# A change to a kernel

A Trainium2 kernel in raw Bass. Each change is traced through the code before it is run; then its result is given, and at the end why.

## The inputs

From the reference program:

~~~python
kernel_name = 'mk_seq_preln_d2_jaxref_r8_3e2ecb'
~~~

The reference program's inputs, by name, type and shape:

~~~text
L0_attn_inputs: float32 [4, 512, 128]
L0_attn_A: float32 [128]
L0_attn_BC: float32 [128, 128]
L0_ffn_wqkv: float32 [2, 128, 1536]
L0_ffn_q_scale: float32 [2, 64]
L0_ffn_k_scale: float32 [2, 64]
L0_ffn_wo: float32 [2, 512, 128]
L0_ffn_ln_g: float32 [2, 128]
L0_ffn_ln_b: float32 [2, 128]
L0_ffn_w1: float32 [2, 128, 682]
L0_ffn_b1: float32 [2, 682]
L0_ffn_w2: float32 [2, 341, 128]
L0_ffn_b2: float32 [2, 128]
L1_attn_Wq: float32 [128, 128]
L1_attn_bq: float32 [128]
L1_attn_Wk: float32 [128, 128]
L1_attn_bk: float32 [128]
L1_attn_Wv: float32 [128, 1024]
L1_attn_bv: float32 [1024]
L1_attn_gamma: float32 [128]
L1_attn_beta: float32 [128]
L1_ffn_gate_w: float32 [128, 32]
L1_ffn_shared_gate_w: float32 [128, 256]
L1_ffn_shared_up_w: float32 [128, 256]
L1_ffn_shared_down_w: float32 [256, 128]
L1_ffn_routed_gate_w: float32 [32, 128, 256]
L1_ffn_routed_up_w: float32 [32, 128, 256]
L1_ffn_routed_down_w: float32 [32, 256, 128]
~~~

## The kernel

This version passes the check below. Parts that the changes do not touch are left out, as marked.

~~~python
import concourse.bass as bass
from concourse import mybir
from contextlib import ExitStack
FP = mybir.dt.float32
BF = mybir.dt.bfloat16
I32 = mybir.dt.int32
U32 = mybir.dt.uint32
ALU = mybir.AluOpType
ACT = mybir.ActivationFunctionType
AX = mybir.AxisListType
P = 128
BATCH, SEQ = 4, 512
TOK = BATCH * SEQ
NT = SEQ // P
TILES = TOK // P
EPS = 1e-5
BANK = 512
LAYERS, HEADS, DH, WIN = 2, 8, 64, 64
INNER = HEADS * DH
HP = HEADS // 2
BLOCKS = LAYERS * BATCH
NTILES = NT * BLOCKS
HID, HC = 341, 3
HW = -(-HID // HC)
VW = DH + 1
H1, DK = 8, 16
GRP = 8
VG = P // GRP
PARTS = 6
RUNS = ((0, 0, 0, 3), (3, 0, 1, 2), (5, 0, 2, 1))
LEAD = 22
DRAIN_MAX = 8
KS = PARTS * DK
NSH = 3
EXP, INTER = 32, 256
IC = INTER // P
PER = 4
HALF = P // PER
# ... lines 39 to 45 stand in the diff
ROW = P + 1
NEG = -1e30
def head_at(j):
    return 2 * (j % HP) + j // HP
def build(nc, A, out):
    with ExitStack() as ctx:
        def sb(name, shape, dt=FP):
            return ctx.enter_context(nc.sbuf_tensor(name, shape, dt))
        def sem(name):
            return ctx.enter_context(nc.semaphore(name))
        region_w = sb("region_w", [P, EXP * EW + 88])
        region_a, region_d = region_w[:, 0:EXP * 2 * INTER], region_w[:, EXP * 2 * INTER:]
        region_b = sb("region_b", [P, 10400])
        region_r = sb("region_r", [P, 2 * 4096])
        sizes = {"region_a": EXP * 2 * INTER, "region_d": EXP * IC * P + 88, "region_b": 10400, "region_r": 2 * 4096}
        homes = {"region_a": region_a, "region_d": region_d, "region_b": region_b, "region_r": region_r}
        used = dict.fromkeys(sizes, 0)
        def part(region, width, dt=FP):
            name = next(n for n in homes if homes[n] is region)
            at = used[name]
            used[name] = at + width
            assert used[name] <= sizes[name], (name, used[name])
            return region[:, at:at + width]
        KZW = WIN + SEQ
        kT = [part(region_a, HP * KZW).rearrange("p (h t) -> p h t", h=HP) for _ in range(2)]
        v_al = [part(region_a, NT * HEADS * VW).rearrange("p (t h d) -> p t h d", t=NT, h=HEADS) for _ in range(2)]
# ... lines 72 to 78 stand in the diff
        hnT = part(region_a, SEQ)
        wqkv = [part(region_d, 3 * INNER) for _ in range(LAYERS)]
        wo = [part(region_d, 4 * P).rearrange("p (c n) -> p c n", c=4) for _ in range(LAYERS)]
        w1 = [part(region_d, 2 * HC * HW).rearrange("p (g c n) -> p g c n", g=2, c=HC) for _ in range(LAYERS)]
        w2 = [part(region_d, HC * P).rearrange("p (c n) -> p c n", c=HC) for _ in range(LAYERS)]
        tab_c, tab_s = (part(region_d, LAYERS * NT * 2 * DH).rearrange("p (l t z d) -> p l t z d", l=LAYERS, t=NT, z=2)
                        for _ in range(2))
        v_off = [part(region_b, NT * HEADS * VW).rearrange("p (t h d) -> p t h d", t=NT, h=HEADS) for _ in range(2)]
        sdiff = [part(region_b, HEADS * P).rearrange("p (h k) -> p h k", h=HEADS) for _ in range(2)]
        act = part(region_b, HC * SEQ)[0:HW].rearrange("p (c t) -> p c t", c=HC)
        qn = [part(region_b, 2 * INNER) for _ in range(2)]
        hs = part(region_b, SEQ).rearrange("p (t n) -> p t n", t=NT)
        rot = [part(region_r, 2 * INNER) for _ in range(2)]
        rotb = [part(region_r, 2 * INNER) for _ in range(2)]
        o_sb = [part(region_r, INNER) for _ in range(2)]
        ybase = part(region_r, SEQ).rearrange("p (t c) -> p t c", t=NT)
        y_late = [part(region_r, SEQ).rearrange("p (t c) -> p t c", t=NT) for _ in range(2)]
        xr = sb("xr", [P, TILES, P])
        y = [sb(f"y{s}", [P, NT, P]) for s in range(2)] + y_late
        hT = [sb(f"hT{s}", [P, SEQ]) for s in range(2)]
        pts = [sb(f"pts{i}", [P, HEADS, P]) for i in range(2)]
        rot_b = sb("rot_b", [P, 2 * INNER])
        hT_scan = [rot_b[:, s * SEQ:(s + 1) * SEQ] for s in range(2)]
        oT = [sb(f"oT{i}", [P, 4, P]) for i in range(2)]
        warm = sb("warm", [P, 1])
        ident = sb("ident", [P, P])
        ident_b = sb("ident_b", [P, P], BF)
        down_one = sb("down_one", [P, P])
        carry = sb("carry", [P, P])
        mask_b = sb("mask_b", [P, 2, P], BF)
        a_col = sb("a_col", [P, 1])
        bc_w = sb("bc_w", [P, P])
        ln_gb = sb("ln_gb", [P, LAYERS, 2])
        b1 = sb("b1", [HW, LAYERS, 2, HC])
        b2 = sb("b2", [P, LAYERS, P])
        stats = [sb(f"stats{i}", [P, NT, 6]) for i in range(2)]
        mv = [sb(f"mv{i}", [P, NT, 2]) for i in range(2)]
        rstd = [sb(f"rstd{i}", [P, NT]) for i in range(2)]
        ssum = sb("ssum", [P, 2 * HEADS])
        ssum_c = [sb(f"ssum_c{i}", [P, 2 * HEADS]) for i in range(2)]
        nbias = [sb(f"nbias{i}", [P, NT]) for i in range(2)]
        zero4 = sb("zero4", [P, NT])
        var_eps = [sb(f"var_eps{i}", [P, NT]) for i in range(2)]
        eps = sb("eps", [P, NT])
        neg_half = sb("neg_half", [P, 2 * HEADS])
        rnorm = sb("rnorm", [P, 2 * HEADS])
        smx = [sb(f"smx{i}", [P, HEADS]) for i in range(2)]
        orec = [sb(f"orec{i}", [P, 2, 4]) for i in range(2)]
        V1_AT = 28 * 2 * INTER
        def stack(region, at):
            return region[:, at:at + H1 * SEQ // 2].bitcast(BF).rearrange("p (h t) -> p h t", h=H1)
        half_st = H1 * SEQ // 2
# ... lines 131 to 137 left out
        z1, xn1 = y[0], [hT[0], region_r[:, 0:SEQ], hT[0], hT[0]]
        qk_late = [pts[0][:, i * 4:(i + 1) * 4, :].rearrange("p h q -> p (h q)") for i in range(2)]
        qk_f = [[rot_b[:, i * SEQ:(i + 1) * SEQ] for i in range(2)]] + [qk_late] * (BATCH - 1)
# ... lines 141 to 157 left out
        parts_dram = nc.dram_tensor("parts_dram", (2, 3, P, SEQ), BF).ap()
        wx = region_w[:, 0:EXP * EW].rearrange("p (e n) -> p e n", e=EXP)
        rows_m = region_b[:, half_st:half_st + TILES * ROW].rearrange("p (t c) -> p t c", t=TILES)
        h_m, row_id = rows_m[:, :, 0:P], rows_m[:, :, P:ROW].bitcast(U32)
# ... lines 162 to 171 left out
        rows_in = [pts[1][:, i, :] for i in range(AHEAD)]
# ... lines 173 to 176 left out
        ys = [region_r[:, 7424 + i * P:7424 + (i + 1) * P] for i in range(AHEAD)]
        warm2 = hT[1][:, 448:449]
        row_ids = region_r[:, 1536:1536 + PAIRS].bitcast(U32)
        rmax, rev2, esc, score, slot_f = (region_r[:, 1568 + i * TILES:1568 + (i + 1) * TILES] for i in range(5))
        slot_i = region_r[:, 1648:1664].bitcast(U32)
        exp_of = region_r[0:1, 1856:1856 + PER * PAIRS].bitcast(I32)
# ... lines 183 to 193 left out
        xs_dram = nc.dram_tensor("xs_dram", (SLOT_ROWS, ROW), FP).ap()
# ... lines 195 to 201 left out
        S = {n: sem(n) for n in (
# ... lines 203 to 207 left out
            "hnT_mm", "hnT_sb", "up_mm", "gelued", "acted", "down_mm", "y_out", "stored")}
        x_in = [sem(f"x_in{b}") for b in range(BATCH)]
        v_off_in = [sem(f"v_off_in{t}") for t in range(NT)]
        T = {n: sem("l1_" + n) for n in (
            "w_in", "wv_in", "wv", "q_bias", "vv", "ones_row", "zero", "ones", "xn_mm", "xn_sb", "qk_mm", "v_mm", "v_sb", "part", "rest", "parts", "stored",
# ... lines 213 to 215 left out
        M = {n: sem("moe_" + n) for n in (
            "zeros", "zeroed", "w_x", "w_in", "w_gate", "lg_used", "tri", "hT_mm", "hT_sb", "logits", "step", "rmax", "esc", "hot", "ranked",
            "row_mm", "rank_read", "slots", "counted", "scaled", "up_mm", "silu", "acted", "down_mm", "x4s", "scattered",
            "w_one", "w_two", "ids_in", "xT_mm", "xT_sb", "gu_mm", "r_silu", "r_act", "actT_mm", "actT_sb", "y_mm", "y_sb")}
        xs_in = [sem(f"moe_xs_in{i}") for i in range(AHEAD)]
        ys_out = [sem(f"moe_ys_out{i}") for i in range(AHEAD)]
        block = ctx.enter_context(nc.Block())
        def l1_steps():
# ... lines 224 to 249 left out
            yield from (("s_up", 0, 0), ("end", last, 0), ("silu", 0, 0), ("rstat", last, 0), ("scatter", 1, 0), ("scatter", 2, 0),
# ... lines 251 to 254 left out
                        ("s_up", 3, 0), ("silu", 3, 0), ("gate", 2, 1), ("add", 0, 0), ("add", 1, 0), ("row", 0, 0),
                        ("s_up", 3, 1), ("silu", 3, 1), ("gate", 3, 0), ("s_down", 2, 0), ("copies", 0, 0), ("gate", 3, 1),
                        ("s_down", 3, 0), ("copies", 1, 0), ("add", 2, 0), ("copies", 2, 0), ("add", 3, 0))
# ... lines 258 to 264 left out
        def layer_steps():
# ... lines 266 to 278 left out
            for i in range(NTILES):
# ... lines 280 to 312 left out
                if t == 3:
                    yield from of(BLOCKS, ("base", k))
# ... lines 315 to 347 left out
            yield from (("base", b), ("up", m - 3))
# ... lines 349 to 393 left out
        def turned(n, half):
# ... lines 395 to 397 left out
            return dst, src, tab_s[:, k // BATCH, t, :, half * 32:half * 32 + 32].unsqueeze(2).to_broadcast([P, 2, HEADS, 32])
# ... lines 399 to 401 left out
        def _(sp):
            def x_load(b):
                sp.dma_start(xr[:, b * NT:(b + 1) * NT, :], A["x"][b * SEQ:(b + 1) * SEQ, :].rearrange("(t p) c -> p t c", p=P))\
# ... lines 405 to 433 left out
                need(sp, v_off_in[t], 16 * (2 if t else 1) * k)
                if t:
                    sp.dma_start(v_off[p][0:WIN, t], v_al[p][WIN:P, t - 1]).then_inc(v_off_in[t], 16)
                sp.dma_start(v_off[p][WIN:P, t], v_al[p][0:WIN, t]).then_inc(v_off_in[t], 16)
            chunks = [2 * c for c in (5, 6, 7, 8, 11, 12, 13, 14, 15, 0, 3, 4, 1, 2, 10, 9)]
            def l1(what, b, i):
                g = 16 * b + i
                if what == "wv":
                    sp.wait_ge(S["rotated"], NTILES)
                    sp.dma_start(wv_raw, A["wv"]).then_inc(T["wv_in"], 16)
                    sp.dma_start(bv_raw, A["bv"].partition_broadcast(P)).then_inc(T["wv_in"], 16)
                if what == "probs" and g == 48:
                    sp.wait_ge(T["f_mm"], 48)
                    for dst, src in ((consts, A["consts"]), (tri_f, A["tri"]), (sg, A["sg"]), (su, A["su"]),
                                     (sd, A["sd"].rearrange("(c p) n -> p c n", p=P))):
                        sp.dma_start(dst, src).then_inc(M["w_in"], 16)
                if what == "probs" and i in (0, 3, 6, 13):
                    e0 = chunks.pop(0)
                    need(sp, T["ex"], g)
                    if e0 == 20:
                        sp.wait_ge(T["v_sb"], BATCH)
                    if e0 == 18:
                        sp.wait_ge(T["pv"], 8 * (BATCH - 1))
                    sp.dma_start(wx[:, e0:e0 + 2, :], A["wx"][:, e0:e0 + 2, :]).then_inc(M["w_x"], 16)
                if what == "split":
                    if b:
                        sp.wait_ge(st_in[b - 1], 16 * 2 * len(RUNS))
                    for z in range(2):
                        sp.wait_ge(T["parts"], 2 * b + z + 1)
                        sp.dma_start(parts_dram[z, :, :, :].rearrange("r p t -> p r t"), qk_parts[b][z]).then_inc(T["stored"], 16)
                if what == "load":
                    sp.wait_ge(T["stored"], 32 * (b + 1))
                    if b < 2:
                        sp.wait_ge(S["o_mm"], NTILES - (0 if b else NT))
                    if b == 2:
                        sp.wait_ge(T["v_mm"], b)
                    for row, at_q, at_k, n in RUNS:
                        for z, (st, at) in enumerate(((qst, at_q), (kst, at_k))):
                            sp.dma_start(st[b][row * DK:(row + n) * DK, :, :],
                                         parts_dram[z, at:at + n, :, :].rearrange("r (d h) t -> (r d) h t", h=H1))\
                              .then_inc(st_in[b], 16)
                if what == "shift":
                    sp.wait_ge(T["ms_sb"], b + 1)
                    for j in range(NSH):
                        sp.dma_start(qst[b][KS + j:KS + j + 1, :, :].rearrange("p h (q t) -> p (h q) t", q=NT),
                                     shift_p[:, j, :]).then_inc(sh_in[b], 16)
            for what, n in layer_steps():
                if what == "l1":
                    l1(*n)
                if what == "v":
# ... lines 484 to 492 stand in the diff
            for k in range(BATCH):
                rows = kst[k][KS:KS + NSH, :, :].rearrange("p h (n t) -> p (h n) t", t=P)
                sp.dma_start(rows, ones_row.unsqueeze(1).to_broadcast([NSH, H1 * NT, P])).then_inc(T["ones"], 16)
            sp.dma_start(gate_w, A["gate"]).then_inc(M["w_gate"], 16)
            sp.wait_ge(M["zeroed"], 16)
            for what, b, i in l1_steps():
                l1(what, b, i)
            sp.wait_ge(M["scattered"], 16 * TILES)
            for r in range(AHEAD):
                sp.dma_start(rows_in[r], xs_dram[r * P:(r + 1) * P, 0:P]).then_inc(xs_in[r], 16)
            sp.dma_start(row_ids, xs_dram[:, P:ROW].bitcast(U32).rearrange("(j p) c -> p (j c)", p=P),
                         allow_slow_non_contiguous=True).then_inc(M["ids_in"], 16)
            for b in range(BATCH):
                sp.wait_ge(M["x4s"], b + 1)
                rows = out[b * SEQ:(b + 1) * SEQ, :].rearrange("(t p) c -> p t c", p=P)
                sp.dma_start(rows, xr[:, b * NT:(b + 1) * NT, :]).then_inc(S["stored"], 16)
            for j in range(PAIRS - AHEAD):
                sp.wait_ge(M["xT_mm"], j + 1)
                sp.dma_start(rows_in[j % AHEAD], xs_dram[(j + AHEAD) * P:(j + AHEAD + 1) * P, 0:P]).then_inc(xs_in[j % AHEAD], 16)
            for r in range(AHEAD):
                sp.wait_ge(ys_out[r], 16 * (PAIRS // AHEAD))
        @block.gpsimd
        def _(pool):
            g = nc.gpsimd
            g.memset(ident[:, :], 0.0).then_inc(S["idn"], 1)
            pool.wait_ge(S["idn"], 1)
            g.affine_select(out=ident[:, :], in_=ident[:, :], compare_op=ALU.not_equal, fill=1.0,
                            base=0, pattern=[[-1, P]], channel_multiplier=1).then_inc(S["idn"], 1)
            g.memset(eps[:, :], EPS).then_inc(S["idn"], 1)
            g.memset(neg_half[:, :], -0.5).then_inc(S["idn"], 1)
            pool.wait_ge(S["idn"], 4)
            def power(m):
                pool.wait_ge(S["ln_mv"], m + 1)
                g.tensor_tensor(var_eps[m % 2][:, :], mv[m % 2][:, :, 1], eps[:, 0:NT], ALU.add).then_inc(S["ln_eps"], 1)
                pool.wait_ge(S["ln_eps"], m + 1)
                g.tensor_tensor(rstd[m % 2][:, :], var_eps[m % 2][:, :], neg_half[:, 0:NT], ALU.pow)\
                 .then_inc(S["ln_rstd"], 1)
            def shift_of(m):
                i = by_act.index(m)
                pool.wait_ge(S["ln_rstd"], m + 1)
                if i == 0:
                    g.memset(zero4[:, :], 0.0).then_inc(S["ln_neg"], 1)
                    pool.wait_ge(S["ln_neg"], 1)
                g.tensor_tensor(nbias[m % 2][:, :], mv[m % 2][:, :, 0], rstd[m % 2][:, :], ALU.mult).then_inc(S["ln_neg"], 1)
                pool.wait_ge(S["ln_neg"], 2 * i + 2)
                g.tensor_tensor(nbias[m % 2][:, :], zero4[:, :], nbias[m % 2][:, :], ALU.subtract).then_inc(S["ln_neg"], 1)
            def constants():
                g.memset(down_one[:, :], 0.0).then_inc(S["idn"], 1)
                g.memset(carry[:, :], 0.0).then_inc(S["idn"], 1)
                pool.wait_ge(S["idn"], 6)
                g.affine_select(out=down_one[:, :], in_=down_one[:, :], compare_op=ALU.not_equal, fill=1.0,
                                base=1, pattern=[[-1, P]], channel_multiplier=1).then_inc(S["idn"], 1)
                g.affine_select(out=carry[:, :], in_=carry[:, :], compare_op=ALU.not_equal, fill=1.0,
                                base=1 - P, pattern=[[-1, P]], channel_multiplier=1).then_inc(S["idn"], 1)
                for p in range(2):
                    g.memset(kT[p][:, :, 0:WIN], 0.0).then_inc(S["zero_p"], 1)
                    g.memset(v_off[p][0:WIN, 0, :, :], 0.0).then_inc(S["zero_p"], 1)
# ... lines 550 to 556 stand in the diff
                g.tensor_tensor(rnorm[:, :], ssum_c[n % 2][:, :], neg_half[:, :], ALU.pow).then_inc(S["rnormed"], 1)
            def rotate(n):
                pool.wait_ge(S["normed"], n + 1)
                need(pool, S["rotated"], n - 1)
                for half in range(2):
                    dst, src, tab = turned(n, half)
                    g.tensor_tensor(dst, src, tab, ALU.mult).then_inc(S["rot_bb"], 1)
            def base(k):
                l, s = divmod(k, BATCH)
                pool.wait_ge(S["y_att"], k + 1)
                need(pool, S["y_out"], k)
                pool.wait_ge(S["par_in"], 3 * 16)
                bb = b2[:, l, :].unsqueeze(1).to_broadcast([P, NT, P])
                last = g.tensor_tensor(ybase[:, :, :], y[s][:, :, :], bb, ALU.add)
                if l == LAYERS - 1:
                    last.then_inc(S["based_y"], 1)
                    pool.wait_ge(S["based_y"], s + 1)
                    last = g.tensor_tensor(ybase[:, :, :], ybase[:, :, :], xr[:, s * NT:(s + 1) * NT, :], ALU.add)
                last.then_inc(S["based"], 1)
            def l1(what, b, i):
                if what == "stat":
                    n = ln_no["stat", b]
                    pool.wait_ge(S["ln_mv"], n + 1)
                    g.tensor_tensor(var_eps[n % 2][:, :], mv[n % 2][:, :, 1], eps[:, 0:NT], ALU.add).then_inc(T["vv"], 1)
                    pool.wait_ge(T["vv"], 2 * b + 1)
                    g.tensor_tensor(var_eps[n % 2][:, :], var_eps[n % 2][:, :], eps[:, 0:NT], ALU.mult).then_inc(T["vv"], 1)
                    pool.wait_ge(T["vv"], 2 * b + 2)
                    g.tensor_tensor(var_eps[n % 2][:, :], var_eps[n % 2][:, :], mv[n % 2][:, :, 1], ALU.add).then_inc(S["ln_eps"], 1)
                    pool.wait_ge(S["ln_eps"], n + 1)
                    g.tensor_tensor(rstd[n % 2][:, :], var_eps[n % 2][:, :], neg_half[:, 0:NT], ALU.pow).then_inc(S["ln_rstd"], 1)
                if what == "zero":
                    if b == 0:
                        pool.wait_ge(S["v_mm"], NTILES)
                        g.memset(ones_row, 1.0).then_inc(T["ones_row"], 1)
                        pool.wait_ge(S["o_mm"], NTILES)
                    if b == 1:
                        pool.wait_ge(T["part"], 4)
                    if b == 2:
                        pool.wait_ge(S["y_out"], BLOCKS)
                        pool.wait_ge(M["zeroed"], 16)
                    g.memset(z_pad(v1[b]), 0.0).then_inc(T["zero"], 1)
                    pool.wait_ge(T["zero"], 2 * b + 1)
                    g.memset(v1[b][:, :, :, VG:VG + 1], 1.0).then_inc(T["zero"], 1)
                if what == "split":
                    for z in range(2):
                        pool.wait_ge(T["part"], 4 * b + z + 1)
                        g.tensor_tensor(qk_f[b][z], qk_f[b][z], part_of(b, z, 0), ALU.subtract).then_inc(T["rest"], 1)
                    for z in range(2):
                        pool.wait_ge(T["part"], 4 * b + z + 3)
                        g.tensor_tensor(part_of(b, z, 2), qk_f[b][z], part_of(b, z, 1), ALU.subtract).then_inc(T["parts"], 1)
                if what == "rstat":
                    power(ln_no["rstat", b])
                if what == "scatter":
                    pool.wait_ge(M["zeroed"], 16)
                    pool.wait_ge(M["slots"], 2 if b == BATCH - 1 else 1)
                    pool.wait_ge(M["scaled"], b + 1)
                    for t in range(b * NT, (b + 1) * NT):
                        g.indirect_dma_start(out=xs_dram[:, :], out_offset=bass.IndirectOffsetOnAxis(ap=slot_i[:, t:t + 1], axis=0),
                                             in_=rows_m[:, t, :], in_offset=None).then_inc(M["scattered"], 16)
            for what, n in layer_steps():
                if what == "l1":
                    l1(*n)
                if what in ("fstat", "nstat"):
                    power(ln_no[what, n])
                    if ln_no[what, n] in by_act:
                        shift_of(ln_no[what, n])
                if (what, n) == ("fstat", 1):
                    constants()
                if what == "ff_rstd":
                    power(ln_no["ff_stats", n])
                if what == "ssq":
                    inverse_lengths(n)
                if what == "rot" and n >= DVE_TURNS:
                    rotate(n)
                if what == "base":
                    base(n)
            l1("zero", 2, 0)
# ... lines 634 to 645 stand in the diff
            act_ = nc.scalar.activation
            def load_table(function):
                need(a, S["warm"], loads[0])
                act_(warm[:, :], ones_f[:, 0:1], function).then_inc(S["warm"], 1)
                loads[0] += 1
            loads = [0]
            a.wait_ge(S["ones_f"], 1)
            load_table(ACT.Exp)
            def stream_low(k):
                a.wait_ge(S["yT_mm"], k + 1)
                need(a, S["v_mm"], NT * (k - 1))
                act_(hT[k % 2][0:64, :], ps[0:64, 2 * BANK:3 * BANK], ACT.Copy).then_inc(S["hT_lo"], 1)
            def norm_apply(m, b):
                i = by_act.index(m)
                a.wait_ge(S["ln_neg"], 2 * i + 3)
                for t in range(NT):
                    last = act_(y[b][:, t, :], xr[:, b * NT + t, :], ACT.Identity, scale=rstd[m % 2][:, t:t + 1],
                                bias=nbias[m % 2][:, t:t + 1])
                last.then_inc(S["ln_act"], 1)
            def squares(n):
                a.wait_ge(S["qk_mm"], n + 1)
                need(a, S["ssq"], n)
                act_(sq, bank(qk_bank(n), of=2), ACT.Square).then_inc(S["squared"], 1)
            def values_sb(n):
                k, t = divmod(n, NT)
                a.wait_ge(S["v_mm"], n + 1)
                need(a, S["o_mm"], n - 2 * NT + 1)
                if n == 0:
                    a.wait_ge(S["zero_p"], 6)
                if n >= 2 * NT:
                    a.wait_ge(v_off_in[t], 16 * (2 if t else 1) * (k - 1))
                act_(v_al[k % 2][:, t, :, 0:DH], bank(2).rearrange("p (h d) -> p h d", h=HEADS), ACT.Copy)\
                    .then_inc(S["v_sb"], 1)
            def heads_sb(n):
                k, t = divmod(n, NT)
                a.wait_ge(S["qkT_mm"], n + 1)
                need(a, S["s_mm"], n - 2 * NT + 2)
                act_(qT[k % 2][:, :, t * P:(t + 1) * P], bank(6).rearrange("p (h t) -> p h t", h=HP), ACT.Copy)\
                    .then_inc(S["qT_sb"], 1)
                act_(kT[k % 2][:, :, WIN + t * P:WIN + (t + 1) * P], bank(7).rearrange("p (h t) -> p h t", h=HP), ACT.Copy)\
                    .then_inc(S["kT_sb"], 1)
            def exponentials(n):
                need(a, S["o_mm"], n - 1)
                for z in range(2):
                    a.wait_ge(S["pT_mm"], 2 * n + z + 1)
                    act_(pts[n % 2][:, z * HP:(z + 1) * HP, :].rearrange("p h q -> p (h q)"), bank(6 + z), ACT.Exp)\
                        .then_inc(S["exped"], 1)
            def outputs_sb(n):
                a.wait_ge(S["oT_mm"], n + 1)
                need(a, S["wo_mm"], n - 1)
                act_(oT[n % 2].rearrange("p c t -> p (c t)"), bank(2), ACT.Copy).then_inc(S["oT_sb"], 1)
            def shifted_sb(k):
                a.wait_ge(S["hs_mm"], k + 1)
                need(a, S["hnT_mm"], k)
                act_(hs[:, :, 64:P], bank(2)[:, 0:SEQ // 2].rearrange("p (t c) -> p t c", t=NT), ACT.Copy)\
# ... lines 701 to 723 left out
            def l1(what, b, i):
# ... lines 725 to 733 left out
                if what == "qk":
                    if b == 1:
                        a.wait_ge(S["o_mm"], NTILES)
                    if b > 1:
                        a.wait_ge(T["parts"], 2 * b)
                        a.wait_ge(T["stored"], 32 * b)
# ... lines 740 to 752 left out
                if what == "probs":
                    a.wait_ge(T["f_mm"], 16 * b + i + 1)
                    if (b, i) == (0, 0):
                        a.wait_ge(S["y_out"], BLOCKS)
                        a.wait_ge(T["stored"], 32)
# ... lines 758 to 773 left out
                if what == "copies":
                    if b == 0:
                        a.wait_ge(M["slots"], 3)
                        a.wait_ge(M["w_x"], 16 * 16)
                    weights_two(b, expert_two(b))
                if what == "rpre":
                    a.wait_ge(M["hT_mm"], b + 1)
                    act_(hT_m[:, b * SEQ:(b + 1) * SEQ], bank(l1_bank[what, b, i]), ACT.Copy).then_inc(M["hT_sb"], 1)
# ... lines 782 to 833 left out
            for j in range(PAIRS):
                if j + 3 < PAIRS:
                    weights_two(j + 3, e)
                if j + 4 < PAIRS:
                    e = expert_two(j + 4)
                if j + 2 < PAIRS:
                    gate_sb(j + 2)
                if j + 3 < PAIRS:
                    tokens_sb(j + 3)
                if j + 1 < PAIRS:
                    back_sb(j + 1)
        @block.vector
        def _(v):
# ... lines 847 to 870 left out
            def scan(b):
# ... lines 872 to 874 left out
                d.tensor_tensor_scan(hT_scan[b % 2], a_col[:, 0:1].to_broadcast([P, SEQ]), bank(scan_bank(b)), 0.0,
                                     ALU.mult, ALU.add).then_inc(S["scanned"], 1)
            def recurrence_out(b):
                v.wait_ge(S["bc_mm"], b + 1)
                d.tensor_tensor(x_of(b), x_of(b), bank(out_bank(b)).rearrange("p (t c) -> p t c", t=NT),
                                ALU.add).then_inc(S["x1"], 1)
            def tables():
# ... lines 882 to 884 left out
                for l in range(LAYERS):
                    for z in range(2):
                        d.tensor_tensor(tab_c[:, l, :, z, :], base_c[:, :, z, :],
                                        scales[:, l, 0, z, :].unsqueeze(1).to_broadcast([P, NT, DH]), ALU.mult)
                        d.tensor_tensor(tab_s[:, l, :, z, :], base_s[:, :, z, :],
                                        scales[:, l, 1, z, :].unsqueeze(1).to_broadcast([P, NT, DH]), ALU.mult)
# ... lines 891 to 893 left out
            def stream_high(k):
                v.wait_ge(S["yT_mm"], k + 1)
                need(v, S["v_mm"], NT * (k - 1))
                d.tensor_copy(hT[k % 2][64:P, 1:SEQ], ps[64:P, 2 * BANK:3 * BANK - 1]).then_inc(S["hT_hi"], 1)
            def squares_sum(n):
                v.wait_ge(S["squared"], n + 1)
                need(v, S["ssq_c"], n)
                d.tensor_reduce(ssum[:, :], sq.rearrange("p (h d) -> p h d", d=DH), AX.X, ALU.add).then_inc(S["ssq"], 1)
# ... lines 902 to 904 left out
            def normalise(n):
                v.wait_ge(S["rnormed"], n + 1)
                need(v, S["rot_bb"], 2 * n - 2)
                d.tensor_tensor(qn[n % 2].rearrange("p (h d) -> p h d", d=DH),
                                bank(qk_bank(n), of=2).rearrange("p (h d) -> p h d", d=DH),
                                rnorm[:, :].unsqueeze(2).to_broadcast([P, 2 * HEADS, DH]), ALU.mult)\
                 .then_inc(S["normed"], 1)
            def scale_cos(n):
# ... lines 913 to 915 left out
                d.tensor_tensor(rot[n % 2].rearrange("p (z h d) -> p z h d", z=2, h=HEADS),
                                qn[n % 2].rearrange("p (z h d) -> p z h d", z=2, h=HEADS),
                                tab_c[:, k // BATCH, t, :, :].unsqueeze(2).to_broadcast([P, 2, HEADS, DH]), ALU.mult)\
                 .then_inc(S["rot_a"], 1)
            def rotate(n):
                v.wait_ge(S["rot_a"], n + 1)
                v.wait_ge(S["rot_bb"], 2 * n + 2)
                d.tensor_tensor(rot[n % 2], rot[n % 2], rotb[n % 2], ALU.add).then_inc(S["rotated"], 1)
            def scores_out(n):
# ... lines 925 to 929 left out
                d.tensor_tensor(sdiff[n % 2], sc, smx[n % 2][:, :].unsqueeze(2).to_broadcast([P, HEADS, P]),
                                ALU.subtract).then_inc(S["diffed"], 1)
            def o_out(n):
# ... lines 933 to 938 left out
                d.tensor_tensor(o_sb[n % 2].rearrange("p (b h d) -> p b h d", b=2, h=4), ob[:, :, :, 0:DH],
                                orec[n % 2][:, :, :].unsqueeze(3).to_broadcast([P, 2, 4, DH]), ALU.mult)\
                 .then_inc(S["o_norm"], 1)
            def y_att(k):
                ys = y[k % BATCH]
                v.wait_ge(S["wo_mm"], NT * (k + 1))
                d.tensor_tensor(ys[:, :, :], ys[:, :, :], bank(3).rearrange("p (t c) -> p t c", t=NT),
                                ALU.add).then_inc(S["y_att"], 1)
                v.wait_ge(S["y_att"], k + 1)
                need(v, S["hnT_mm"], k)
                d.tensor_copy(hs[:, :, 0:64], ys[:, :, 0:64]).then_inc(S["hs_lo"], 1)
            def gated_l0(m):
# ... lines 951 to 953 left out
                d.scalar_tensor_tensor(out=act[:, c, :], in0=ps[0:HW, up_bank(m) * BANK:(up_bank(m) + 1) * BANK],
                                       scalar=b1[:, l, 0, c:c + 1], in1=gel, op0=ALU.add,
                                       op1=ALU.mult).then_inc(S["acted"], 1)
            def y_out(k):
# ... lines 958 to 961 left out
                d.tensor_tensor(dst, ybase[:, :, :], bank(down_bank(k)).rearrange("p (t c) -> p t c", t=NT),
                                ALU.add).then_inc(S["y_out"], 1)
# ... lines 964 to 968 left out
            def choose(b, at):
# ... lines 970 to 980 left out
                d.tensor_tensor(te(m1[:, 0:n]), lg, top.unsqueeze(2).to_broadcast([P, NT, EXP]), ALU.is_equal)\
                 .then_inc(M["lg_used"], 1)
                v.wait_ge(M["lg_used"], b + 1)
                link(d.tensor_tensor(te(m2[:, 0:n]), te(m1[:, 0:n]),
                                     consts[:, 0:EXP].unsqueeze(1).to_broadcast([P, NT, EXP]), ALU.mult))
                link(d.tensor_reduce(rev2[:, tiles], te(m2[:, 0:n]), AX.X, ALU.max))
                d.tensor_tensor(hot[:, tiles, :], te(m2[:, 0:n]), rev2[:, tiles].unsqueeze(2).to_broadcast([P, NT, EXP]),
                                ALU.is_equal).then_inc(M["hot"], 1)
                v.wait_ge(M["hot"], b + 1)
            def scale_rows(b):
# ... lines 991 to 993 left out
                link(d.tensor_scalar(sc, esc[:, tiles], 1.0, None, ALU.add))
                link(d.reciprocal(sc, sc))
                v.wait_ge(M["hT_mm"], b + 1)
                d.tensor_copy(row_id[:, tiles, :], consts[:, P + b * NT:P + (b + 1) * NT].unsqueeze(2))
                d.tensor_tensor(h_m[:, tiles, :], h_m[:, tiles, :], sc.unsqueeze(2).to_broadcast([P, NT, P]), ALU.mult)\
                 .then_inc(M["scaled"], 1)
            def whole(dst):
                link(d.tensor_scalar(dst, dst, ROUNDER, None, ALU.add))
                link(d.tensor_scalar(dst, dst, -ROUNDER, None, ALU.add))
            def per_tile(dst, cnt):
                link(d.tensor_scalar(dst, cnt, (HALF - 1) / 2, 1.0 / HALF, ALU.add, ALU.mult))
            def te(x):
                return x.rearrange("p (t e) -> p t e", e=EXP)
            def each(x, n):
                return x.unsqueeze(1).to_broadcast([P, n, EXP])
            def slots_a(at):
# ... lines 1010 to 1013 left out
                link(d.tensor_tensor_scan(incl_a, ones_f[:, :], tiles_a, 0.0, ALU.mult, ALU.add))
# ... lines 1015 to 1019 left out
                link(d.tensor_tensor(te(m1[:, 0:n * EXP]), te(m1[:, 0:n * EXP]), each(first_a, n), ALU.add))
                link(d.tensor_tensor(te(m2[:, 0:n * EXP]), te(m1[:, 0:n * EXP]), hot[:, 0:n, :], ALU.mult))
                link(d.tensor_reduce(slot_f[:, 0:n], te(m2[:, 0:n * EXP]), AX.X, ALU.add))
                d.tensor_copy(slot_i[:, 0:n], slot_f[:, 0:n]).then_inc(M["slots"], 1)
# ... lines 1024 to 1026 left out
                link(d.tensor_reduce(count_a, at_most_a, AX.X, ALU.add))
                link(d.tensor_tensor(count_a, count_a, over_a, ALU.subtract))
            def slots_b(at):
# ... lines 1030 to 1034 left out
                link(d.tensor_tensor_scan(incl_b, ones_f[:, :], more_b, 0.0, ALU.mult, ALU.add))
                link(d.scalar_tensor_tensor(out=base_b, in0=incl_b, scalar=incl_a[:, EXP - 1:EXP], in1=more_b, op0=ALU.add,
# ... lines 1037 to 1039 left out
                d.tensor_tensor(part, rank_b, each(first_a, n), ALU.add).then_inc(M["rank_read"], 1)
                v.wait_ge(M["rank_read"], 2)
                link(d.tensor_tensor(over, over, each(shift_b, n), ALU.mult))
                link(d.tensor_tensor(part, part, over, ALU.add))
                link(d.tensor_tensor(part, part, hot[:, t0:TILES, :], ALU.mult))
                link(d.tensor_reduce(slot_f[:, t0:TILES], part, AX.X, ALU.add))
                d.tensor_copy(slot_i[:, t0:TILES], slot_f[:, t0:TILES]).then_inc(M["slots"], 1)
            def expert_list():
                link(d.tensor_scalar(at_most_b, incl_b, row_in_b, None, ALU.is_le))
                link(d.tensor_reduce(count_b, at_most_b, AX.X, ALU.add))
                d.tensor_tensor(count_b, count_b, count_a, ALU.add).then_inc(M["counted"], 1)
# ... lines 1051 to 1057 left out
            def add_s(b):
                v.wait_ge(M["down_mm"], b + 1)
                xb = xr[:, b * NT:(b + 1) * NT, :]
                d.tensor_tensor(xb, xb, bank(6 + b % 2).rearrange("p (t c) -> p t c", t=NT), ALU.add).then_inc(M["x4s"], 1)
# ... lines 1062 to 1068 left out
            def l1(what, b, i):
# ... lines 1070 to 1080 left out
                if what == "sums":
                    v.wait_ge(T["wv_in"], 32)
                    d.tensor_reduce(wvg, wv_raw.rearrange("p (c j) -> p c j", j=GRP), AX.X, ALU.add)
                    d.tensor_reduce(bvg, bv_raw.rearrange("p (c j) -> p c j", j=GRP), AX.X, ALU.add).then_inc(T["wv"], 1)
                if what == "val":
# ... lines 1086 to 1090 left out
                    d.tensor_tensor(v1[b % 3][:, :, :, 0:VG], bank(l1_bank[what, b, i]).rearrange("p (t h g) -> p t h g", t=NT, h=H1),
                                    bvg.rearrange("p (h g) -> p h g", h=H1).unsqueeze(1).to_broadcast([P, NT, H1, VG]),
                                    ALU.add).then_inc(T["v_sb"], 1)
# ... lines 1094 to 1112 left out
                if what == "end":
# ... lines 1114 to 1118 left out
                    d.tensor_tensor(att[:, :, :].rearrange("p t c -> p (t c)").rearrange("p (b j g) -> p b j g", b=2, j=16),
                                    o[:, :, :, 0:VG], arec[:, :, :].unsqueeze(3).to_broadcast([P, 2, 16, VG]), ALU.mult)\
# ... lines 1121 to 1123 left out
                    d.tensor_tensor(xb, xb, att[:, :, :], ALU.add).then_inc(T["x3"], 1)
# ... lines 1125 to 1134 left out
                if what == "add":
# ... lines 1136 to 1141 left out
                if what == "copies":
                    if b == 0:
                        v.wait_ge(M["slots"], 3)
                        v.wait_ge(M["w_x"], 16 * 16)
                    weights_one(b, [expert_of(b, w) for w in (1, 2)])
                if what == "row":
                    v.wait_ge(M["row_mm"], 1)
                    at = l1_bank[what, b, i] * BANK
                    d.tensor_scalar(exp_of, ps[0:1, at:at + PER * PAIRS], float(EXP - 1), None, ALU.min).then_inc(M["slots"], 1)
# ... lines 1151 to 1214 left out
            def routed_sb(j):
                v.wait_ge(M["y_mm"], j + 1)
                if j >= AHEAD:
                    v.wait_ge(ys_out[j % AHEAD], 16 * (j // AHEAD))
                d.tensor_copy(ys[j % AHEAD], bank(6 + j % 2)[:, 0:P]).then_inc(M["y_sb"], 1)
# ... lines 1220 to 1222 left out
            for j in range(PAIRS):
                if j + 3 < PAIRS:
                    weights_one(j + 3, pair)
                if j + 4 < PAIRS:
                    pair = [expert_of(j + 4, 1)]
                if j + 2 < PAIRS:
                    gated(j + 2)
                if j + 4 < PAIRS:
# ... lines 1231 to 1233 left out
        def _(pe):
# ... lines 1235 to 1294 left out
            def masks(n):
# ... lines 1296 to 1299 left out
                for w in range(2):
                    for par in range(2):
                        rows = slice(DH * par, DH * (par + 1))
                        mm(bank(4 + par)[w * WIN:(w + 1) * WIN, :].rearrange("p (h k) -> p h k", h=HP), ident_b[rows, rows],
                           mask_b[rows, 1 if t + w == 0 else 0, :].unsqueeze(1).to_broadcast([WIN, HP, P]),
# ... lines 1305 to 1359 left out
            def shifted(k):
                ys = y[k % BATCH]
# ... lines 1362 to 1365 left out
                dst = bank(2)[:, 0:SEQ // 2].rearrange("p (t c) -> p t c", t=NT)
                mm(dst, down_one[:, :], ys[:, :, 64:P], start=True, stop=False, skip_group_check=True)
                mm(dst[:, 1:NT, :], carry[:, :], ys[:, 0:NT - 1, 64:P], start=False, stop=True,
# ... lines 1369 to 1411 left out
            def shared_up(n, n0):
                c, b = n % IC, n // IC
                for z, w in enumerate((sg, su)):
                    last = mm(bank(n0 + z), w[:, c * P:(c + 1) * P], hT_m[:, b * SEQ:(b + 1) * SEQ], start=True, stop=True)
                last.then_inc(M["up_mm"], 1)
            def rank_a(n0):
# ... lines 1418 to 1420 left out
                for t in range(n - 1):
                    mm(rows[:, t + 1:, :], ones_b, hot[:, t, :].unsqueeze(1).to_broadcast([P, n - 1 - t, EXP]), start=False,
# ... lines 1423 to 1426 left out
            def rank_b(n0):
                n = TILES - NT
                rows, cnt = bank(n0, NT * EXP).rearrange("p (t e) -> p t e", e=EXP), bank(n0 + 1, EXP)
                for t in range(n):
                    mm(cnt, ones_b, hot[:, t, :], start=(t == 0), stop=False, skip_group_check=True)
                    mm(rows, ones_b, hot[:, t, :].unsqueeze(1).to_broadcast([P, NT, EXP]), start=(t == 0), stop=False,
# ... lines 1433 to 1436 left out
                for t in range(n, TILES - 1):
                    mm(rows[:, t - n + 1:, :], ones_b, hot[:, t, :].unsqueeze(1).to_broadcast([P, TILES - 1 - t, EXP]), start=False,
# ... lines 1439 to 1449 left out
            def l1(what, b, i):
# ... lines 1451 to 1459 left out
                if what == "row":
                    n0 = l1_banks(what, b, i, (M["slots"], 3), 1)
                    pe.wait_ge(M["counted"], 1)
                    mm(ps[0:1, n0 * BANK:n0 * BANK + PER * PAIRS], count_b[0:PER * PAIRS, :], ident[0:PER * PAIRS, 0:PER * PAIRS],
# ... lines 1464 to 1516 left out
                if what == "route":
# ... lines 1518 to 1520 left out
                    for t in range(NT):
                        c0 = b * SEQ + t * P
# ... lines 1523 to 1574 left out
            def tokens_T(j):
                pe.wait_ge(xs_in[j % AHEAD], 16 * (j // AHEAD + 1))
                tr(bank(j % 2)[:, 0:P], rows_in[j % AHEAD], ident[:, :]).then_inc(M["xT_mm"], 1)
# ... lines 1578 to 1606 left out
            pe.wait_ge(M["slots"], 3)
# ... lines 1608 to 1617 left out
            for j in range(PAIRS):
                if j + 2 < PAIRS:
                    gate_up(j + 2)
                if j + 3 < PAIRS:
                    first[j + 3] = first_of(j + 3)
                    tokens_T(j + 3)
                if j + 1 < PAIRS:
                    gated_T(j + 1)
                down(j)
def rotary_tables(np):
    f = np.float32
    half = np.arange(0, DH, 2, dtype=f)
    inv = (f(1.0) / np.power(f(10000.0), half / f(DH))).astype(f)
    t = np.arange(SEQ, dtype=f)
    fr = t[:, None] * inv[None, :]
    fr = np.concatenate([fr, fr], -1)
    base = (half + f(0.4 * DH)) / f(1.4 * DH)
    power = (t - SEQ // 2) / f(WIN // 2)
    sc = np.power(base[None, :], power[:, None]).astype(f)
# ... lines 1637 to 1641 left out
    def lay(x):
        return np.ascontiguousarray(x.reshape(NT, P, 2, DH).transpose(1, 0, 2, 3).astype(f))
    return lay(c), lay(s)
def routing_constants(np):
    row = np.concatenate([EXP - np.arange(EXP), np.arange(P - EXP)])
    ids = P * np.arange(TILES)[None, :] + np.arange(P)[:, None]
    return np.concatenate([np.broadcast_to(row, (P, P)), ids], 1).astype(np.float32)
def selector(np):
    sel = np.zeros((P, 2, 2, VG + 1), np.float32)
# ... lines 1651 to 1654 left out
    return sel.reshape(P, 2, 2 * (VG + 1))
def arrays_of(np, i):
    def c(a):
        return np.ascontiguousarray(a)
    def by_dim(a):
        a = np.asarray(a)
        return c(a.reshape(a.shape[:-1] + (H1, DK)).swapaxes(-1, -2).reshape(a.shape))
    tab_c, tab_s = rotary_tables(np)
    q = np.arange(P)[:, None] % WIN
    k = np.arange(P)[None, :]
    inside = (q <= k) & (k <= q + WIN)
    first = inside & ~(k < WIN)
    f = np.float32
    mask = np.stack([np.where(inside, f(0), f(NEG)), np.where(first, f(0), f(NEG))], 1)
    qs, ks = np.asarray(i["L0_ffn_q_scale"]), np.asarray(i["L0_ffn_k_scale"])
    def swap(a):
        return np.concatenate([a[:, DH // 2:], a[:, :DH // 2]], -1)
    scales = np.stack([np.stack([qs, ks], 1), np.stack([swap(qs), swap(ks)], 1)], 1)
    w1, b1, w2 = (np.asarray(i["L0_ffn_" + n]) for n in ("w1", "b1", "w2"))
    w1 = np.pad(w1.reshape(LAYERS, P, 2, HID), ((0, 0),) * 3 + ((0, HC * HW - HID),)).reshape(LAYERS, P, 2, HC, HW)
    b1 = np.pad(b1.reshape(LAYERS, 2, HID), ((0, 0),) * 2 + ((0, HC * HW - HID),)).reshape(LAYERS, 2, HC, HW)
    w2 = np.pad(w2, ((0, 0), (0, HC * HW - HID), (0, 0))).reshape(LAYERS, HC, HW, P)
    return {
        "x": c(np.asarray(i["L0_attn_inputs"]).reshape(TOK, P)),
        "a": c(np.asarray(i["L0_attn_A"]).reshape(P, 1)),
        "bc": c(i["L0_attn_BC"]),
        "tab_c": tab_c, "tab_s": tab_s, "mask": c(mask.astype(f)),
        "scales": c(scales.reshape(LAYERS, 2, 2, DH)),
        "wqkv": c(i["L0_ffn_wqkv"]), "wo": c(i["L0_ffn_wo"]), "w1": c(w1), "w2": c(w2),
        "b1": c(b1.transpose(3, 0, 1, 2)), "b2": c(i["L0_ffn_b2"]),
        "wq": by_dim(i["L1_attn_Wq"]), "wk": by_dim(i["L1_attn_Wk"]), "wv": c(i["L1_attn_Wv"]), "bv": c(i["L1_attn_bv"]),
        "bqk": c(np.stack([by_dim(i["L1_attn_bq"]), by_dim(i["L1_attn_bk"])], 1)),
        "gb1": c(np.stack([np.asarray(i["L1_attn_gamma"]), np.asarray(i["L1_attn_beta"])], 1)),
        "sel": selector(np),
        "sg": c(i["L1_ffn_shared_gate_w"]), "su": c(i["L1_ffn_shared_up_w"]), "sd": c(i["L1_ffn_shared_down_w"]),
        "gate": c(i["L1_ffn_gate_w"]),
        "wx": c(np.concatenate([np.asarray(i["L1_ffn_routed_gate_w"]).transpose(1, 0, 2),
                                np.asarray(i["L1_ffn_routed_up_w"]).transpose(1, 0, 2),
                                np.asarray(i["L1_ffn_routed_down_w"]).reshape(EXP, IC, P, P).transpose(2, 0, 1, 3)
                                .reshape(P, EXP, IC * P)], -1)),
        "consts": routing_constants(np),
        "tri": c(np.triu(np.ones((P, P), np.float32), 1)),
        "ln_gb": c(np.stack([np.asarray(i["L0_ffn_ln_g"]), np.asarray(i["L0_ffn_ln_b"])], 1).transpose(2, 0, 1)),
    }
def kernel(**inputs):
    import numpy as _np
    import concourse.bacc as _bacc
    from concourse import mybir as _mybir
    from concourse.bass_utils import run_bass_kernel_spmd as _run
    nc = _bacc.Bacc("TRN2", target_bir_lowering=False, num_devices=1)
# ... lines 1705 to 1711 stand in the diff
~~~

## The check

Each version is built for the chip and then run in the instruction-level simulator with its race detector on. The run must end, and the outputs must be finite and agree with the reference within bounds. A version can fail by a data race, a semaphore race, a deadlock, NaN or inf, wrong values, a read of memory that it has not written, or a refusal by the build. The simulator fills memory that was never written with NaN and refuses most reads of bytes that still belong to an earlier tile.

## Change 1, to the kernel above

~~~diff
--- before.py
+++ after.py
@@ -39,7 +39,6 @@
 SLOTS = TOK // HALF + EXP - 1
 PAIRS = -(-SLOTS // PER)
 EW = 2 * INTER + IC * P
-SKIP = 1e30
 ROUNDER = 2.0 ** 23
 AHEAD, WBUF = 4, 5
 SLOT_ROWS = PAIRS * P
@@ -72,7 +71,7 @@
         qT = [part(region_a, HP * SEQ).rearrange("p (h t) -> p h t", h=HP) for _ in range(2)]
         sq = part(region_a, 2 * INNER)
         gel = part(region_a, SEQ)[0:HW]
-        ZEROS = 4 * ROW
+        ZEROS = ROW
         zeros = part(region_a, ZEROS)
         used["region_a"] = EXP * 2 * INTER - SEQ - 4 * P
         wq, wk, wvg, bvg = (part(region_a, P) for _ in range(4))
@@ -484,9 +483,9 @@
                     shift_values(n)
                 if (what, n) == ("v", 3):
                     sp.wait_ge(M["zeros"], 2)
-                    n_z = SLOT_ROWS // P * ROW // ZEROS
-                    sp.dma_start(xs_dram.rearrange("(p r) c -> p (r c)", p=P).rearrange("p (n z) -> p n z", z=ZEROS),
-                                 zeros.unsqueeze(1).to_broadcast([P, n_z, ZEROS])).then_inc(M["zeroed"], 16)
+                    sp.dma_start(xs_dram.rearrange("(j p) c -> p j c", p=P),
+                                 zeros.unsqueeze(1).to_broadcast([P, PAIRS, ROW])).then_inc(M["zeroed"], 16)
+                    sp.dma_start(out[TOK:TOK + P, :], zeros[:, 0:P]).then_inc(S["stored"], 16)
             sp.wait_ge(S["y_out"], BLOCKS)
             sp.wait_ge(T["ones_row"], 1)
             sp.wait_ge(T["wv"], 1)
@@ -550,7 +549,7 @@
                     g.memset(v_al[p][:, :, :, DH:VW], 1.0).then_inc(S["zero_p"], 1)
                 g.memset(zeros, 0.0).then_inc(M["zeros"], 1)
                 pool.wait_ge(M["zeros"], 1)
-                g.memset(zeros.rearrange("p (n c) -> p n c", c=ROW)[:, :, P:ROW], SKIP).then_inc(M["zeros"], 1)
+                g.iota(zeros[:, P:ROW].bitcast(I32), pattern=[[0, 1]], base=TOK, channel_multiplier=1).then_inc(M["zeros"], 1)
             def inverse_lengths(n):
                 pool.wait_ge(S["ssq_c"], n + 1)
                 need(pool, S["normed"], n)
@@ -634,12 +633,11 @@
             for what, b, i in l1_steps():
                 l1(what, b, i)
             pool.wait_ge(M["ids_in"], 16)
-            pool.wait_ge(S["stored"], 16 * BATCH)
+            pool.wait_ge(S["stored"], 16 * (BATCH + 1))
             for j in range(PAIRS):
                 pool.wait_ge(M["y_sb"], j + 1)
                 g.indirect_dma_start(out=out[:, :], out_offset=bass.IndirectOffsetOnAxis(ap=row_ids[:, j:j + 1], axis=0),
-                                     in_=ys[j % AHEAD], in_offset=None, bounds_check=TOK - 1, oob_is_err=False,
-                                     compute_op=ALU.add)\
+                                     in_=ys[j % AHEAD], in_offset=None, compute_op=ALU.add)\
                  .then_inc(ys_out[j % AHEAD], 16)
         @block.scalar
         def _(a):
@@ -1705,7 +1703,7 @@
     arrays = arrays_of(_np, inputs)
     args = {n: nc.dram_tensor(f"in_{n}", a.shape, _mybir.dt.from_np(a.dtype), kind="ExternalInput").ap()
             for n, a in arrays.items()}
-    out = nc.dram_tensor("out_0", (TOK, P), _mybir.dt.float32, kind="ExternalOutput").ap()
+    out = nc.dram_tensor("out_0", (TOK + P, P), _mybir.dt.float32, kind="ExternalOutput").ap()
     build(nc, args, out)
     r = _run(nc, [{f"in_{n}": a for n, a in arrays.items()}], core_ids=[0])
-    return r.results[0]["out_0"].reshape(BATCH, SEQ, P)
+    return r.results[0]["out_0"][0:TOK].reshape(BATCH, SEQ, P)
~~~

### Trace

**Step 1. The hunks.**
1. `SKIP` goes.
2. `ZEROS` falls from `4 * ROW` to `ROW`, so `zeros` (in `region_a`) shrinks from 516 to 129 floats.
3. On the SP queue the fill of `xs_dram` becomes `"(j p) c -> p j c"` with a broadcast over `PAIRS`. A second DMA writes `out[TOK:TOK + P, :]` from `zeros[:, 0:P]` and adds 16 to `S["stored"]`.
4. On Pool the memset of the id column becomes an `iota` with base `TOK` and multiplier 1; `M["zeros"]` still gets 1.
5. Pool's wait on `S["stored"]` goes from 64 to 80. The final indirect DMA loses `bounds_check` and `oob_is_err`.
6. `out_0` grows to `(TOK + P, P)` and the return slices `[0:TOK]`.

**Step 2. Numbers.** `HALF` = 128 // 4 = 32. `SLOTS` = 2048 // 32 + 31 = 95. `PAIRS` = 24, `SLOT_ROWS` = 3072, `ROW` = 129, `TOK` = 2048. The view of `xs_dram` is [128, 24, 129], and the broadcast source `[P, PAIRS, ROW]` matches. `ZEROS` and `SKIP` have no other use in the printed lines. The last dim is a contiguous run of 516 bytes, so there are 3072 runs over 16 engines, far below 65,535 per engine.

**Step 3. Is the new id column right?** The memset writes all 129 columns and raises `M["zeros"]` to 1. `pool.wait_ge(M["zeros"], 1)` precedes the iota, which writes 2048 + p as int32 into column 128 and raises it to 2. SP waits for 2. The bitcast keeps 4 bytes, the operand is in SBUF, and iota belongs to GpSimd. Row `j * 128 + p` receives id 2048 + p: 2048 at p = 0, 2175 at p = 127. Both lie inside the 2176 rows of the enlarged output. Real rows overwrite the whole row including the id, through `in_=rows_m[:, t, :]`, after `M["zeroed"]` reaches 16. The ids are read as U32 after `sp.wait_ge(M["scattered"], 16 * TILES)`. No id is out of bounds.

**Step 4. Are indices unique within one final DMA?** Column j of `row_ids` holds for partition p either a token id below 2048 or 2048 + p. Padding ids differ by p, and each token occupies one slot. Unique within one DMA.

**Step 5. `S["stored"]` values.** The new DMA gives 16 and the four block stores give 64, a total of 80. Pool waits for 80, the full sum, so a partial mix cannot meet it. The padding rows of `out` are therefore initialised before the first accumulate. No deadlock: SP issues all five without needing Pool's final loop first.

**Step 6. How long must `zeros` live?** Its place: `kT` takes 2 × 4 × 576 = 4608, `v_al` 2 × 2080 to 8768, `qT` 2 × 2048 to 12864, `sq` 1024 to 13888, `gel` 512 to 14400. So `zeros` is columns 14400 to 14528 of `region_a`, which is `region_w[:, 0:16384]`. `EW` = 768, and `wx` lays expert e at 768e. Expert 18 covers 13824 to 14591, so its load overwrites all of `zeros`. That load is `sp.dma_start(wx[:, e0:e0 + 2, :], ...)` with `e0` = 18, the last chunk (2 × 9).

**Step 7. What ended the reads before?** The one DMA that read `zeros` raised `M["zeroed"]`. SP waits `sp.wait_ge(M["zeroed"], 16)` before `l1_steps`, and Pool waits for it before `g.memset(z_pad(v1[b]), 0.0)` at b == 2. Where v1[2] lies is in lines left out, though that wait suits a place over `zeros` (`V1_AT` is 14336).

**Step 8. What ends the new DMA's read?** It reads columns 14400 to 14527 and raises only `S["stored"]`. The sole printed wait on that name is Pool's wait for 80 near the end. `M["zeroed"]` belongs to the DMA issued before it and says nothing of the new one. The waits before the load of chunk 18 are `need(sp, T["ex"], g)`, `T["pv"]` and the general `M["zeroed"]`; none concerns `S["stored"]`.

**Step 9. Does the shared SP queue close this?** The Trainium skill's DMA page says two DMAs through one engine are not ordered: descriptors start in order, but the completion semaphore is the ordering an author has. It does grant that on one engine's queue a later descriptor's completion implies an earlier one has finished reading, so a long-later load is very unlikely to disturb this read in time. But nothing orders across the 16 engines, and no semaphore carries the new read's end to the writer. The explicit `M["zeroed"]` wait on the same queue treats this very hazard as needing a semaphore. A detector that goes by semaphores would report the read of `zeros` against the overwrite; one that credits queue order may not.

**Step 10. Do final DMAs collide with each other?** Pool waits only `M["y_sb"]` ≥ j + 1 before DMA j. `ys_out[j % AHEAD]` is awaited by Vector only for j + 4. So DMAs 0 to 3 may be in flight together. Previously padding rows were skipped by the bounds check, and token ids were unique over all pairs. Now padding in slot rows p of pair 0 and p of pair 1 both accumulate into `out[2048 + p]`. Experts fill 32-row slots, so tails are unfilled in most experts and positions such as p = 31 or 63 are likely to be padding in neighbouring pairs. The DMA page states that an accumulate reads its destination and writes it later with nothing holding the bytes, and demands the earlier DMA's semaphore. That wait is absent. The rows are dropped by `[0:TOK]`, so values do not suffer, but the accesses are unordered.

**Step 11. Remaining places.** Padding rows in `xs_dram` are zeros in columns 0 to 127, as before, so their results should be finite. `ys` already feeds every row. The larger output is fully written: blocks for 0 to 2047 and the new DMA for the rest. `part` still fits since `zeros` shrank.

**Step 12. Weighing.** Arithmetic, ids, bounds and semaphore totals hold. Two orderings do not. The new read of `zeros` ends on a semaphore nobody awaits before that memory is reused, which holds on every schedule and is met first. The padding rows also take unordered accumulates from consecutive DMAs. Values of the returned rows should be right, so the forecast is a reported data race, with doubt over how much queue order the detector credits.

Verdict before the run: it fails with a data race (chance of passing: 29 in 100).

### Result

The version failed with a data race.

~~~text
RaceCondition: Single-core race (core 0)
READ(out_0) without proper synchronization with prior op WRITE(out_0) that updates moe_ys_out0 to 16, but this READ only waited on moe_ys_out0 >= 0. Both are SDMA packets (numbered per (queue, engine) ring, over the whole run, in the order their producers registered them): prior is packet #16 on SWDGE queue 0 (qPoolDynamic) engine 13; current is packet #18 on SWDGE queue 0 (qPoolDynamic) engine 13: same ring (engine 13), but no packet from #16 up to (not including) #18 carries DMB, and a bit on the later packet itself orders nothing before it. Remedy: DMB on the earlier packet (or one between  [cut]
Prior Instruction I-925 :  PL DMACopy out=[dt.float32@out_0_set:[[128, 2176], [1, 128]]] in=[dt.float32@region_r_set+7424:[[8192, 128], [1, 128]], dt.uint32@region_r_set+1536:[[8192, 128], [1, 1]], R[Pool_last_index_923]] queue=qPoolDynamic mode=Copy oob_is_err=True cce_op=AluOpType.add single_packet=False ant_dge_precooked=False  update:S[moe_ys_out0]+=16
Current Instruction I-933 :  PL DMACopy out=[dt.float32@out_0_set:[[128, 2176], [1, 128]]] in=[dt.float32@region_r_set+7680:[[8192, 128], [1, 128]], dt.uint32@region_r_set+1538:[[8192, 128], [1, 1]], R[Pool_last_index_931]] queue=qPoolDynamic mode=Copy oob_is_err=True cce_op=AluOpType.add single_packet=False ant_dge_precooked=False  update:S[moe_ys_out2]+=16
~~~

## Trying a fix

Step 10: READ I-933 is pair 2 (`ys` at 7680, ids 1538), prior WRITE I-925 pair 0 (7424, 1536). Both may name one row 2048 + p; `moe_ys_out0` was awaited only to 0, and ring 13 supplies no barrier. Each accumulate needs its predecessor's completion.

~~~diff
--- before.py
+++ after.py
@@ -637,4 +637,6 @@
             for j in range(PAIRS):
                 pool.wait_ge(M["y_sb"], j + 1)
+                if j:
+                    pool.wait_ge(ys_out[(j - 1) % AHEAD], 16 * ((j - 1) // AHEAD + 1))
                 g.indirect_dma_start(out=out[:, :], out_offset=bass.IndirectOffsetOnAxis(ap=row_ids[:, j:j + 1], axis=0),
                                      in_=ys[j % AHEAD], in_offset=None, compute_op=ALU.add)\
~~~

Pool now awaits pair j - 1's full count before issuing pair j, so all 24 accumulates form a chain. Pair j + 3, which next raises the same semaphore, is issued after that wait, so counts stay exact. Each awaited DMA is already issued, so no deadlock appears. The read of `zeros` in step 8 keeps its own doubt, but this run passed that reuse unreported. A later hidden fault is the remaining risk. Chance of passing: 91 in 100.

The patched version passed the check.

The run confirms that chaining the 24 accumulates removes the reported race and ends without deadlock; the patched version was not run on a chip. The patch cures the fault: every dump row's accumulates are now ordered, whatever pairs share it. It keeps the whole change but gives up the overlap of up to four scatters. No other printed place shows the same slip. The `zeros` read stays as it was, unreported in both runs.

## Why change 1 failed

The rule is on the Trainium skill's DMA page: an accumulate reads its destination and writes it later, with nothing holding the bytes in between, so the earlier DMA's semaphore must be awaited. Before the change, `bounds_check=TOK - 1, oob_is_err=False` skipped the padding slots, and each token holds one slot, so no two scatters named one row.

On a chip sums may be lost, but only in rows that `[0:TOK]` drops, so returned values are unharmed.

The trace in hindsight. The forecast was right, but the fault ranked first was not the reported one. Step 10 decided it.

Step 12 is false where it says that the `zeros` read "holds on every schedule and is met first". The message names `out_0`, and the patched version passes with that read still ending on `S["stored"]` alone.

Step 9 is very probably false in "no semaphore carries the new read's end". SP waits on `T["stored"]` for later 128-partition DMAs on its own queue, 16 engines each; by the DMA page their completion implies that earlier reads there have finished. That this wait precedes chunk 18 is likely; `l1_steps` is partly left out. Step 8's list of the waits before that load is incomplete in the same way: it omits SP's other waits in program order, `T["stored"]` among them.

Step 7's place of v1[2] rested on left-out lines.

To carry over. When skipped rows of an accumulating indirect DMA are redirected to dump rows, check that dump ids are unique across all DMAs that can be in flight together, not only within one; where they are not, each DMA must be ordered after the full completion of every earlier one that may name one of its rows. A chain through all of them, as in the patch, is one way to do so.
